# Four-layer graph network: gated, hypergraph, attention and mesh message passing

A Trainium2 kernel in raw Bass, and a series of changes to it. Each change is traced through the code, then its result is given.

The kernel first sorts the edges by node block into two lists, each of `T` = 880 tiles of 128 edges. Seven passes then walk a list in `PASS_ITERS` = 55 turns of two chunks of eight tiles: the GpSimd queue gathers table rows by indirect DMA into the 16 slots of `rows`, the vector engine builds one-hot matrices, the tensor engine multiplies the two (in the edge pass, the edge activations and the one-hot matrices) into PSUM, and the vector engine adds each result to `acc` at the offset of the tile's block number. The scalar engine refills the index ring and, in the attention and edge passes, computes weights or activations. Between passes, node stages work through 26 chunks of 256 nodes held in `x_nm` and `x_fm`. Counting semaphores such as `summed`, `added` and `row_landed` order the engines inside a pass, and `end_stage` is a five-engine barrier between stages.

## The inputs

The reference program's inputs, by name, type and shape:

~~~text
x: float32 [6250, 128]
src: int32 [106250]
dst: int32 [106250]
L0_gnn_lin_w: float32 [128, 128]
L0_gnn_lin_b: float32 [128]
L0_gnn_weight: float32 [3, 128, 128]
L0_gnn_w_ih: float32 [384, 128]
L0_gnn_w_hh: float32 [384, 128]
L0_gnn_b_ih: float32 [384]
L0_gnn_b_hh: float32 [384]
L1_gnn_hyperedge_weight: float32 [6250]
L1_gnn_W: float32 [128, 128]
L1_gnn_b: float32 [128]
L1_gnn_gamma: float32 [128]
L1_gnn_beta: float32 [128]
L2_gnn_kernel: float32 [128, 128]
L2_gnn_kernel1: float32 [128, 128]
L2_gnn_kernel2: float32 [128, 128]
L2_gnn_gamma: float32 [128]
L2_gnn_beta: float32 [128]
L3_gnn_We1: float32 [256, 128]
L3_gnn_be1: float32 [128]
L3_gnn_We2: float32 [128, 128]
L3_gnn_be2: float32 [128]
L3_gnn_Wn1: float32 [256, 128]
L3_gnn_bn1: float32 [128]
L3_gnn_Wn2: float32 [128, 128]
L3_gnn_bn2: float32 [128]
~~~

## The kernel

This version passes the check below. Parts that the changes do not touch are left out, as marked.

~~~python
from contextlib import ExitStack
import concourse.bass as bass
from concourse import mybir
F32 = mybir.dt.float32
I32 = mybir.dt.int32
I16 = mybir.dt.int16
U8 = mybir.dt.uint8
ALU = mybir.AluOpType
ACT = mybir.ActivationFunctionType
AX_X = mybir.AxisListType.X
P = 128
N = 6250
E = 106250
NB = (N + P - 1) // P
NBP = 52
NP = NBP * P
CB = 2
CN = CB * P
NODE_ITERS = NP // (2 * CN)
EC = 832
E_FULL = E // EC
E_REST = E - E_FULL * EC
CH = 8
T = -(-((E + NB * (P - 1)) // P) // (2 * CH)) * 2 * CH
PASS_ITERS = T // (2 * CH)
TP = T + 2 * CH
W = 132
SC = 16
SCATTER_ITERS = EC // (2 * SC)
PAD_NODE = 63 * P
PAD_LOCAL = 255
MASKB = 128
ST = 250
NST = N // ST
EPS = 1e-5
GRU_LAYERS = 3
class Count:
    def __init__(self, sem, base):
        self.sem, self.base = sem, base
def wait(eng, sem, value):
    if isinstance(value, int) and value <= 0:
        return
    if isinstance(sem, Count):
        eng.wait_ge(sem.sem, value + sem.base)
    else:
        eng.wait_ge(sem, value)
def turns(eng, count, body):
    body(0)
    with eng.Fori(1, count) as i:
        body(i)
def gnn(nc, d):
    ctx = ExitStack()
    with ctx:
        def sb(name, shape, dt=F32):
            return ctx.enter_context(nc.sbuf_tensor(name, shape, dt))
        def sem(name):
            return ctx.enter_context(nc.semaphore(name))
        def dram(name, shape, dt=F32):
            return nc.dram_tensor(name, shape, dt, kind="Internal").ap()
# ... lines 60 to 65 left out
        local = [sb(f"local{k}", [P, TP]) for k in range(2)]
        block_of = [sb(f"block_of{k}", [P, T], I16) for k in range(2)]
        rows = sb("rows", [P, 2 * CH, W])
        onehot = sb("onehot", [P, 2 * CH, P])
# ... lines 70 to 87 left out
        ps = ctx.enter_context(nc.psum_tensor("ps", [P, 8, 512], F32))
        acc_nm = acc[:, :].rearrange("p (b w) -> p b w", w=W)
        stage_nm = stage[:, :].rearrange("p (b w) -> p b w", w=W)
        stage_rows = stage[:, 0:NP].rearrange("p (b f) -> p b f", f=P)
        w_comb = w_late[:, 0:9 * P].rearrange("p (l m) -> p l m", l=3)
# ... lines 93 to 102 left out
        packed = [acc[:, (6 + k) * EC:(7 + k) * EC].bitcast(I32) for k in range(2)]
        mask = big[:, 0:NB * EC // 4].bitcast(U8).rearrange("p (b c) -> p b c", c=EC)
        m0 = NB * EC // 4
        blk_f = big[:, m0:m0 + EC]
        pos = x_fm[:, 0:EC]
# ... lines 108 to 111 left out
        diag = big[:, m0 + EC + 2 * MASKB:m0 + EC + 3 * MASKB]
        tiny = big[:, m0 + EC + 3 * MASKB:m0 + EC + 3 * MASKB + 8]
        tiny_i = big[:, m0 + EC + 3 * MASKB + 8:m0 + EC + 3 * MASKB + 16].bitcast(I32)
        tile_iota = x_fm[:, 4 * EC:4 * EC + T]
        tile_ge = x_fm[:, 4 * EC + T:4 * EC + 2 * T]
        sel_blocks = x_fm[:, 4 * EC + 2 * T:4 * EC + 2 * T + P]
        assert 4 * EC + 2 * T + P <= NP
        trash = stage[:, 16 * P:16 * P + EC - E_REST].bitcast(I32)
        fill = stage[:, 20 * P:20 * P + T].bitcast(I32)
        h0_slots = m0 + EC + 3 * MASKB + 16
        assert h0_slots + 6 * CN <= 2 * NP
        list_in = stage[:, 0:T].bitcast(I32)
        raw_w = stage[:, 0:10 * P].rearrange("p (m f) -> p m f", f=P)
        tr_w = stage[:, 10 * P:16 * P].rearrange("p (m f) -> p m f", f=P)
        edge_list = [dram(f"edge_list{k}", (P * T + EC, 1), I32) for k in range(2)]
        widths = [P, P, P, P + 1, P + 1, P + 3, P]
        table = [dram(f"table{p}", (NP, w)) for p, w in enumerate(widths)]
        degree_row = dram("degree_row", (NP, 1))
        stage_end = sem("stage_end")
        boundary = {}
        def end_stage(eng, nc_eng):
            boundary[eng] = boundary.get(eng, 0) + 1
            nc_eng.drain().then_inc(stage_end, 1)
            eng.wait_ge(stage_end, 5 * boundary[eng])
        row_landed = [sem(f"row_landed{s}") for s in range(2 * CH)]
        rows_opened = sem("rows_opened")
        made = {}
        def S(name):
            if name not in made:
                made[name] = sem(name)
            return made[name]
        NC = 2 * NODE_ITERS
        moves = {"idx_ready": TP // CH, "summed": T, "added": T, "hot_ready": T // CH + 1, "acc_zero": 1,
# ... lines 145 to 147 left out
        def Q(name, p):
            before = p
            if name == "hot_ready":
                before = sum(m != "att" for m in MODES[:p])
            return Count(S(name), moves.get(name, 0) * before)
        LISTS = [0, 0, 0, 0, 1, 1, 0]
        MODES = ["fm", "fm", "fm", "nm", "nm", "att", "edge"]
        def cslice(c):
            return bass.ds(c * CN, CN)
        def bslice(c):
            return bass.ds(c * CB, CB)
        ring_ohT = stage[:, 0:CH * P].rearrange("p (t e) -> p t e", e=P)
        ring_e = stage[:, CH * P:3 * CH * P].rearrange("p (t e) -> p t e", e=P)
        u1_rows = big[:, 0:NP]
        u2_rows = big[:, NP:2 * NP]
        q_nm = big[:, 0:NP]
        block_regs = {}
        def tile_blocks(eng, k, c):
            if eng not in block_regs:
                block_regs[eng] = [eng.alloc_register(f"block{u}") for u in range(CH)]
            eng.load(block_regs[eng], block_of[k][0:1, bass.ds(CH * c, CH)])
            return [eng.snap(r, min_val=0, max_val=NB - 1) for r in block_regs[eng]]
        def groups(w):
            per = 512 // w
            return [(g, range(g * per, min((g + 1) * per, CH))) for g in range(-(-CH // per))]
        def psum_sum(h, u, w):
            per = 512 // w
            return ps[:, h * -(-CH // per) + u // per, (u % per) * w:(u % per + 1) * w]
        def pass_pool(p, pool):
            idx_ready, summed = Q("idx_ready", p), Q("summed", p)
            def body(i):
                for h in range(2):
                    wait(pool, idx_ready, 2 * i + h + 1)
                    pool.sem_inc(rows_opened, 1)
                    if not isinstance(i, int):
                        wait(pool, summed, 2 * CH * i + CH * h - CH)
                        pool.sem_inc(rows_opened, 1)
                    for u in range(CH):
                        s = h * CH + u
                        nc.gpsimd.indirect_dma_start(
                            rows[:, s, 0:widths[p]], None, table[p][0:N, :],
                            bass.IndirectOffsetOnAxis(idx_ring[:, s:s + 1], 0),
                        ).then_inc(row_landed[s], 16)
            turns(pool, PASS_ITERS, body)
        def pass_act(p, act):
            k, mode = LISTS[p], MODES[p]
            idx_ready, summed = Q("idx_ready", p), Q("summed", p)
            for h in range(2):
                nc.scalar.copy(idx_ring[:, h * CH:(h + 1) * CH],
                               gather_idx[k][:, h * CH:(h + 1) * CH]).then_inc(idx_ready.sem, 1)
            def body(i):
                for h in range(2):
                    c = 2 * i + h
                    if mode == "att":
                        blk = tile_blocks(act, k, c)
                        for u in range(CH):
                            s = h * CH + u
                            wait(act, row_landed[s], 16 * (PASS_ITERS * p + i + 1))
                            nc.scalar.activation(onehot[:, s, :], u1_rows[:, bass.ds(blk[u] * P, P)],
                                                 ACT.Copy, scale=rows[:, s, 129:130]
                                                 ).then_inc(Q("scaled", p).sem, 1)
                    if mode == "edge":
                        for g in range(2):
                            wait(act, Q("flipped", p), 2 * c + g + 1)
                            nc.scalar.copy(ring_ohT[:, 4 * g:4 * g + 4, :].rearrange("p t e -> p (t e)"), ps[:, 4 + g, :]
                                           ).then_inc(Q("flip_copied", p).sem, 1)
                        for g in range(2):
                            wait(act, Q("edge_pre", p), 2 * c + g + 1)
                            nc.scalar.activation(ring_e[:, h * CH + 4 * g:h * CH + 4 * g + 4, :]
                                                 .rearrange("p t e -> p (t e)"), ps[:, 6 + g, :], ACT.Relu
                                                 ).then_inc(Q("edge_act", p).sem, 1)
                    wait(act, summed, CH * c + CH)
                    nc.scalar.copy(idx_ring[:, h * CH:(h + 1) * CH],
                                   gather_idx[k][:, bass.ds(CH * (c + 2), CH)]).then_inc(idx_ready.sem, 1)
            turns(act, PASS_ITERS, body)
        def pass_pe(p, pe):
            k, mode = LISTS[p], MODES[p]
            w = P if mode in ("fm", "edge") else P + 1
            hot_ready, summed, added = Q("weighted" if MODES[p] == "att" else "hot_ready", p), Q("summed", p), Q("added", p)
            def body(i):
                for h in range(2):
                    c = 2 * i + h
                    if mode == "edge":
                        blk = tile_blocks(pe, k, c)
                        wait(pe, hot_ready, c + 1)
                        for g in range(2):
                            wait(pe, Q("flip_copied", p), 2 * (c - 1) + g + 1)
                            for u in range(4):
                                last = nc.tensor.transpose(ps[:, 4 + g, u * P:(u + 1) * P],
                                                           onehot[:, h * CH + 4 * g + u, :], ident[:, :])
                            last.then_inc(Q("flipped", p).sem, 1)
                        for g in range(2):
                            wait(pe, Q("edge_act", p), 2 * (c - 1) + g + 1)
                            wait(pe, Q("flip_copied", p), 2 * c + g + 1)
                            for u in range(4):
                                s = h * CH + 4 * g + u
                                out = ps[:, 6 + g, u * P:(u + 1) * P]
                                wait(pe, row_landed[s], 16 * (PASS_ITERS * p + i + 1))
                                nc.tensor.matmul(out, ident[:, :], rows[:, s, 0:P], start=True, stop=False,
                                                 skip_group_check=True)
                                last = nc.tensor.matmul(out, ring_ohT[:, 4 * g + u, :],
                                                        q_nm[:, bass.ds(blk[4 * g + u] * P, P)],
                                                        start=False, stop=True, skip_group_check=True)
                            last.then_inc(Q("edge_pre", p).sem, 1)
                    elif mode != "att":
                        wait(pe, hot_ready, c + 1)
                    for g, tiles in groups(w):
                        wait(pe, added, CH * (c - 2) + tiles[-1] + 1)
                        if mode == "edge":
                            wait(pe, Q("edge_act", p), 2 * c + g + 1)
                        for u in tiles:
                            s = h * CH + u
                            if mode == "edge":
                                lhs, rhs = ring_e[:, s, :], onehot[:, s, :]
                            else:
                                wait(pe, row_landed[s], 16 * (PASS_ITERS * p + i + 1))
                                if mode == "fm":
                                    lhs, rhs = rows[:, s, 0:P], onehot[:, s, :]
                                elif mode == "nm":
                                    lhs, rhs = onehot[:, s, :], rows[:, s, 0:w]
                                else:
                                    wait(pe, hot_ready, CH * c + u + 1)
                                    lhs, rhs = ring_e[:, s, :], rows[:, s, 0:w]
                            nc.tensor.matmul(psum_sum(h, u, w), lhs, rhs, start=True, stop=True,
                                             skip_group_check=True).then_inc(summed.sem, 1)
            turns(pe, PASS_ITERS, body)
        def pass_dve(p, dve):
            k, mode = LISTS[p], MODES[p]
            w = P if mode in ("fm", "edge") else P + 1
            stride = P if mode in ("fm", "edge") else W
            hot_ready, summed, added = Q("weighted" if MODES[p] == "att" else "hot_ready", p), Q("summed", p), Q("added", p)
            nc.vector.memset(acc[:, :], 0.0).then_inc(Q("acc_zero", p).sem, 1)
            wait(dve, Q("acc_zero", p), 1)
            def hots(c, h):
                nc.vector.tensor_tensor(
                    onehot[:, h * CH:(h + 1) * CH, :],
                    iota[:, :].unsqueeze(1).to_broadcast([P, CH, P]),
                    local[k][:, bass.ds(CH * c, CH)].unsqueeze(2).to_broadcast([P, CH, P]),
                    ALU.is_equal).then_inc(hot_ready.sem, 1)
            if mode != "att":
                hots(0, 0)
            def body(i):
                for h in range(2):
                    c = 2 * i + h
                    blk = tile_blocks(dve, k, c)
                    if mode != "att":
                        hots(c + 1, 1 - h)
                    else:
                        for u in range(CH):
                            s = h * CH + u
                            wait(dve, Q("scaled", p), CH * c + u + 1)
                            nc.vector.scalar_tensor_tensor(
                                ring_e[:, s, :], u2_rows[:, bass.ds(blk[u] * P, P)], rows[:, s, 130:131],
                                onehot[:, s, :], ALU.mult, ALU.max).then_inc(Q("weighed", p).sem, 1)
                        for u in range(CH):
                            s = h * CH + u
                            wait(dve, Q("weighed", p), CH * c + u + 1)
                            nc.vector.scalar_tensor_tensor(
                                ring_e[:, s, :], iota[:, :], local[k][:, bass.ds(CH * c + u, 1)],
                                ring_e[:, s, :], ALU.is_equal, ALU.mult).then_inc(hot_ready.sem, 1)
                    for g, tiles in groups(w):
                        wait(dve, summed, CH * c + tiles[-1] + 1)
                        for u in tiles:
                            dst = acc[:, bass.ds(blk[u] * stride, w)]
                            wait(dve, added, CH * c + u)
                            nc.vector.tensor_tensor(dst, psum_sum(h, u, w), dst, ALU.add).then_inc(added.sem, 1)
            turns(dve, PASS_ITERS, body)
        def tslot(s):
            return ps[:, 4 + s, 0:CN]
        def flip_pe(tag, pe, src, c, s, ready):
            taken, done = (Q("flip_taken_gru", tag), Q("flip_done_gru", tag)) if isinstance(tag, int) else \
# ... lines 319 to 324 left out
        def cut_dve(tag, dve, c, s, slot):
            wait(dve, S("flip_done" + tag), c - 1)
            nc.vector.tensor_copy(slot, x_nm[:, bslice(c), :].rearrange("p b f -> p (b f)")).then_inc(S("cut" + tag), 1)
        class Steps:
            def __init__(self, eng, name, per_chunk, base=0):
                self.eng, self.sem, self.per, self.c, self.n = eng, S(name), per_chunk, 0, 0
                self.base = base
            def chunk(self, c):
                self.c, self.n = c, 0
            def __call__(self, ins):
                self.n += 1
                ins.then_inc(self.sem, 1)
                self.eng.wait_ge(self.sem, self.c * self.per + self.n + self.base)
        chained = []
        def chain(dve):
            if not chained:
                chained.append(Steps(dve, "dve_chain", 0))
            return chained[0]
        def hold(eng):
            eng.sem_inc(S("held"), 1)
        def stats_dve(tag, dve, c, steps):
            hold(dve)
            for b in range(CB):
                nc.vector.bn_stats(st6[:, 0, b, :], x_nm[:, bass.ds(c * CB + b, 1), :]
                                   .rearrange("p b f -> p (b f)")).then_inc(steps.sem, 1)
                steps.n += 1
            dve.wait_ge(steps.sem, steps.c * steps.per + steps.n + steps.base)
            hold(dve)
            for b in range(CB):
                nc.vector.bn_aggr(mv_chunk[:, b, :], st6[:, 0, b, :]).then_inc(steps.sem, 1)
                steps.n += 1
            dve.wait_ge(steps.sem, steps.c * steps.per + steps.n + steps.base)
            nc.vector.tensor_copy(mv[:, bslice(c), :], mv_chunk[:, :, :])
        def norm_dve(tag, dve):
# ... lines 359 to 364 left out
            def body(i):
                for s in range(2 * CB):
                    b = i * 2 * CB + s
                    blk = x_nm[:, bass.ds(b, 1), :].rearrange("p b f -> p (b f)")
                    nc.vector.tensor_scalar(blk, blk, small[:, 2, bass.ds(b, 1)], small[:, 1, bass.ds(b, 1)],
                                            ALU.subtract, ALU.mult).then_inc(S("normed" + tag), 1)
            turns(dve, NODE_ITERS, body)
        def norm_act(tag, act):
            act.wait_ge(S("norm_var" + tag), 1)
            nc.scalar.activation(small[:, 1, :], small[:, 0, :], ACT.Sqrt).then_inc(S("norm_std" + tag), 1)
        def store_norm_sp(tag, sp, dst):
            def body(i):
                sp.wait_ge(S("normed" + tag), (i + 1) * 2 * CB)
                sp.dma_start(dst[bass.ds(i * 2 * CN, 2 * CN), 0:P].rearrange("(b p) f -> p b f", p=P),
                             x_nm[:, bass.ds(i * 2 * CB, 2 * CB), :]).then_inc(S("stored" + tag), 16)
# ... lines 380 to 390 left out
        def batch_dve(tag, dve, src, gamma, beta, scale, shift):
            one = chain(dve)
            for n in range(NST):
                last = nc.vector.bn_stats(bst[:, n, :], src[:, n * ST:(n + 1) * ST])
            one(last)
            one(nc.vector.bn_aggr(bmv[:, :], bst[:, :, :].rearrange("p n s -> p (n s)")))
            nc.vector.tensor_scalar(bmv[:, 1:2], bmv[:, 1:2], EPS, None, ALU.add).then_inc(S("batch_var" + tag), 1)
            dve.wait_ge(S("batch_std" + tag), 1)
            one(nc.vector.reciprocal(scale, scale))
            one(nc.vector.tensor_tensor(scale, scale, gamma, ALU.mult))
            one(nc.vector.tensor_tensor(shift, bmv[:, 0:1], scale, ALU.mult))
            one(nc.vector.tensor_tensor(shift, beta, shift, ALU.subtract))
        def batch_act(tag, act, scale):
            act.wait_ge(S("batch_var" + tag), 1)
            nc.scalar.activation(scale, bmv[:, 1:2], ACT.Sqrt).then_inc(S("batch_std" + tag), 1)
        LIN_B, B_R, B_Z, B_IN, B_HN, HY_B, HY_G, HY_BE, AT_G, AT_BE, N1_B, SCALE, SHIFT = range(13)
        def col(j):
            return cols[:, j:j + 1]
        def vec(ap):
            return ap.rearrange("(p a) -> p a", a=1)
        def tmp(j, s):
            return big[:, NP + (2 * j + s) * CN:NP + (2 * j + s + 1) * CN]
        def tmp_h0(j, s):
            return big[:, h0_slots + (2 * j + s) * CN:h0_slots + (2 * j + s + 1) * CN]
        def tmp_acc(j, s):
            return acc[:, (2 * j + s) * CN:(2 * j + s + 1) * CN]
        block = ctx.enter_context(nc.Block())
        @block.sync
        def _(sp):
# ... lines 420 to 438 left out
            sp.wait_ge(S("x_zero"), 1)
            sp.dma_start(x_nm[:, 0:NB - 1, :], d["x"][0:(NB - 1) * P, :].rearrange("(b p) f -> p b f", p=P)).then_inc(S("x_in"), 16)
            sp.dma_start(x_nm[0:N - (NB - 1) * P, NB - 1, :], d["x"][(NB - 1) * P:N, :]).then_inc(S("x_in"), 16)
            sp.wait_ge(S("consts"), 1)
            sp.dma_start(table[3][:, P:P + 1].rearrange("(b p) f -> p (b f)", p=P), ones[:, 0:NBP],
# ... lines 444 to 454 left out
            def h0_out(i):
                sp.wait_ge(S("h0_staged"), 2 * i + 2)
                sp.dma_start(table[0][bass.ds(i * 2 * CN, 2 * CN), :].rearrange("(b p) f -> p b f", p=P),
                             stage_rows[:, bass.ds(i * 2 * CB, 2 * CB), :]).then_inc(S("h0_stored"), 16)
# ... lines 459 to 471 left out
                    def rows_out(i, p=p):
                        wait(sp, Q("flip_taken_gru", p), 2 * i + 2)
                        sp.dma_start(table[p + 1][bass.ds(i * 2 * CN, 2 * CN), :].rearrange("(b p) f -> p b f", p=P),
                                     stage_rows[:, bass.ds(i * 2 * CB, 2 * CB), :]).then_inc(Q("stored_gru", p).sem, 16)
# ... lines 476 to 492 left out
            def hyper_out(i):
                sp.wait_ge(S("hyper_scaled"), (i + 1) * 2 * CB)
                sp.dma_start(table[4][bass.ds(i * 2 * CN, 2 * CN), 0:P].rearrange("(b p) f -> p b f", p=P),
                             stage_rows[:, bass.ds(i * 2 * CB, 2 * CB), :]).then_inc(S("hyper_stored"), 16)
            turns(sp, NODE_ITERS, hyper_out)
            sp.wait_ge(S("hyper_stored"), 16 * NODE_ITERS)
            sp.wait_ge(S("degree_out"), 16)
            end_stage(sp, nc.sync)
            end_stage(sp, nc.sync)
            end_stage(sp, nc.sync)
            end_stage(sp, nc.sync)
            end_stage(sp, nc.sync)
            end_stage(sp, nc.sync)
            end_stage(sp, nc.sync)
            sp.wait_ge(S("score_cols"), 1)
            def att_out(i):
                sp.dma_start(table[5][bass.ds(i * 2 * CN, 2 * CN), :].rearrange("(b p) f -> p b f", p=P),
                             stage_nm[:, bass.ds(i * 2 * CB, 2 * CB), 0:P + 3]).then_inc(S("att_stored"), 16)
            turns(sp, NODE_ITERS, att_out)
            sp.wait_ge(S("att_stored"), 16 * NODE_ITERS)
            end_stage(sp, nc.sync)
            end_stage(sp, nc.sync)
            end_stage(sp, nc.sync)
            end_stage(sp, nc.sync)
            def edge_out(i):
                sp.wait_ge(S("p_staged"), 2 * i + 2)
                sp.dma_start(table[6][bass.ds(i * 2 * CN, 2 * CN), :].rearrange("(b p) f -> p b f", p=P),
                             stage_rows[:, bass.ds(i * 2 * CB, 2 * CB), :]).then_inc(S("p_stored"), 16)
            turns(sp, NODE_ITERS, edge_out)
            sp.wait_ge(S("p_stored"), 16 * NODE_ITERS)
            end_stage(sp, nc.sync)
            end_stage(sp, nc.sync)
            sp.dma_start(stage[0:1, 0:NP], degree_row.rearrange("(a n) o -> a (n o)", a=1)).then_inc(S("degree_in"), 16)
            end_stage(sp, nc.sync)
            full = NB - 1
            for n in range(full // (2 * CB)):
                sp.wait_ge(S("normed_ln3"), (n + 1) * 2 * CB)
                sp.dma_start(d["out"][n * 2 * CN:(n + 1) * 2 * CN, :].rearrange("(b p) f -> p b f", p=P),
                             x_nm[:, n * 2 * CB:(n + 1) * 2 * CB, :]).then_inc(S("out_stored"), 16)
            sp.wait_ge(S("normed_ln3"), NB)
            sp.dma_start(d["out"][full * P:N, :], x_nm[0:N - full * P, full, :]).then_inc(S("out_stored"), 16)
            sp.wait_ge(S("out_stored"), 16 * (full // (2 * CB) + 1))
            end_stage(sp, nc.sync)
        @block.gpsimd
        def _(pool):
            step = Steps(pool, "const_steps", 0)
# ... lines 539 to 546 left out
            step(nc.gpsimd.affine_select(out=sel_blocks, in_=sel_blocks, compare_op=ALU.is_ge, fill=0.0,
                                         base=NB - 1, pattern=[[0, P]], channel_multiplier=-1))
            step(nc.gpsimd.iota(iota[:, :], pattern=[[1, P]], base=0, channel_multiplier=0,
                                allow_small_or_imprecise_dtypes=True))
# ... lines 551 to 556 left out
                def body(i, k=k):
                    for h in range(2):
                        pool.wait_ge(S("ring_filled"), 2 * (SCATTER_ITERS * k + i) + h + 1)
                        pool.sem_inc(rows_opened, 1)
                        for u in range(SC):
                            s = h * SC + u
                            nc.gpsimd.indirect_dma_start(
                                edge_list[k], bass.IndirectOffsetOnAxis(idx_ring[:, s:s + 1], 0),
                                val_ring[:, s:s + 1], None).then_inc(S(f"scattered{h}"), 16)
# ... lines 566 to 578 left out
        def _(act):
# ... lines 580 to 582 left out
                def body(i, k=k, first=False):
                    for h in range(2):
                        if not first:
                            act.wait_ge(S(f"scattered{h}"), 16 * SC * (SCATTER_ITERS * k + i))
                        c = 2 * i + h
                        nc.scalar.copy(idx_ring[:, h * SC:(h + 1) * SC], slot_addr[k][:, bass.ds(SC * c, SC)])\
                            .then_inc(S("ring_idx"), 1)
                        act.wait_ge(S("ring_idx"), 2 * SCATTER_ITERS * k + c + 1)
                        nc.scalar.copy(val_ring[:, h * SC:(h + 1) * SC], packed[k][:, bass.ds(SC * c, SC)])\
                            .then_inc(S("ring_filled"), 1)
# ... lines 593 to 641 left out
            def hyper_relu(i):
                for s in range(2):
                    c = 2 * i + s
                    wait(act, S("flip_done_hr"), c - 1)
                    nc.scalar.activation(tmp(0, s), big[:, cslice(c)], ACT.Relu,
                                         bias=col(SHIFT), scale=col(SCALE)).then_inc(S("hy_relu"), 1)
# ... lines 648 to 652 left out
                def body(i):
                    for s in range(2):
                        c = 2 * i + s
                        act.wait_ge(S("flip_done" + tag), c + 1)
                        nc.scalar.copy(x_fm[:, cslice(c)], tslot(s)).then_inc(S("flip_taken" + tag), 1)
# ... lines 658 to 661 left out
            def scores(i):
                for s in range(2):
                    c = 2 * i + s
                    act.wait_ge(S("s_ready"), c + 1)
                    nc.scalar.activation(u1_rows[:, cslice(c)], ps[:, 2 + s, 0:CN], ACT.Tanh).then_inc(S("act_sc"), 1)
                    nc.scalar.activation(small[:, 4, bslice(c)], ps[:, 2 + s, CN:CN + CB], ACT.Tanh).then_inc(S("act_sc"), 1)
                    nc.scalar.copy(stage_nm[:, bslice(c), 0:P],
                                   tslot(s).rearrange("p (b f) -> p b f", f=P)).then_inc(S("s_taken"), 1)
            turns(act, NODE_ITERS, scores)
            act.wait_ge(S("act_sc"), 4 * NODE_ITERS)
            nc.scalar.activation(u2_rows, u1_rows, ACT.Exp, scale=0.01).then_inc(S("act_exp"), 1)
            nc.scalar.activation(stage_nm[:, :, P + 1], small[:, 4, :], ACT.Exp).then_inc(S("act_exp"), 1)
            nc.scalar.activation(stage_nm[:, :, P + 2], small[:, 4, :], ACT.Exp, scale=0.01).then_inc(S("act_exp"), 1)
            act.wait_ge(S("act_exp"), 3)
            nc.scalar.activation(u1_rows, u1_rows, ACT.Exp).then_inc(S("act_exp"), 1)
# ... lines 677 to 722 left out
        def _(pe):
            pe.wait_ge(S("consts"), 1)
            for k in range(2):
# ... lines 726 to 732 left out
                for j in range(2):
                    last = nc.tensor.matmul(ps[:, 3 + j, 0:T // 2], sel_blocks,
                                            tile_ge[:, j * (T // 2):(j + 1) * (T // 2)], start=True, stop=True)
                last.then_inc(S("tile_blocks"), 1)
                if k == 0:
                    pe.wait_ge(S("weights_in"), 80)
# ... lines 739 to 765 left out
                def flip_new(c, s, p=p):
                    flip_pe(p, pe, tmp(6, s), c, s, Q("h_ready", p))
# ... lines 768 to 802 left out
            def hyper_rows(i):
                for s in range(2):
                    c = 2 * i + s
                    flip_pe("_hr", pe, tmp(0, s), c, s, S("hy_relu"))
# ... lines 807 to 809 left out
            def to_fm(i):
                for s in range(2):
                    c = 2 * i + s
                    flip_pe("_x2", pe, tmp(0, s), c, s, S("cut_x2"))
            turns(pe, NODE_ITERS, to_fm)
            end_stage(pe, nc.tensor)
            def scores(i):
                for s in range(2):
                    c = 2 * i + s
                    pe.wait_ge(S("xn_ready"), c + 1)
                    for j in range(2):
                        last = nc.tensor.matmul(ps[:, s, j * CN:(j + 1) * CN], w_att[:, (1 + j) * P:(2 + j) * P],
                                                tmp_acc(0, s), start=True, stop=True)
                    last.then_inc(S("sc_ready"), 1)
                    wait(pe, S("s_taken"), c - 1)
                    for b in range(CB):
                        nc.tensor.matmul(ps[:, 4 + s, b * P:(b + 1) * P], tmp_acc(0, s)[:, b * P:(b + 1) * P],
                                         w_att[:, 0:P], start=True, stop=True)
                    pe.wait_ge(S("sc_prod"), c + 1)
                    nc.tensor.matmul(ps[:, 2 + s, 0:CN], ones[:, :], tmp_acc(1, s), start=True, stop=True)
                    for b in range(CB):
                        last = nc.tensor.matmul(ps[:, 2 + s, CN + b:CN + b + 1],
                                                tmp_acc(2, s)[:, b * P:(b + 1) * P], ones[:, 0:1],
                                                start=True, stop=True)
                    last.then_inc(S("s_ready"), 1)
# ... lines 835 to 857 left out
            def node_mlp(i):
                for s in range(2):
# ... lines 860 to 869 left out
                    pe.wait_ge(S("hid_copied"), c + 1)
                    wait(pe, S("mesh_added"), c - 1)
                    for b in range(CB):
                        nc.tensor.matmul(ps[:, 4 + s, b * P:(b + 1) * P], tmp(1, s)[:, b * P:(b + 1) * P], w_n2,
# ... lines 874 to 881 left out
        def _(dve):
# ... lines 883 to 892 left out
            for k in range(2):
# ... lines 894 to 898 left out
                with dve.Fori(0, NB) as b:
                    nc.vector.tensor_scalar(mask[:, bass.ds(b, 1), :].rearrange("p b c -> p (b c)"), blk_f,
                                            iota[:, bass.ds(b, 1)], None, ALU.is_equal, ALU.add,
                                            accum_out=count_b[:, bass.ds(b, 1)]).then_inc(S("masked"), 1)
                dve.wait_ge(S("masked"), NB * (k + 1))
                dve.sem_inc(S("counted"), 1)
                dve.wait_ge(S("totals"), k + 1)
# ... lines 906 to 913 left out
                step(nc.vector.tensor_copy(base, ps[:, 2, 0:MASKB]))
                dve.wait_ge(S("tile_blocks"), k + 1)
                for j in range(2):
                    nc.vector.tensor_copy(block_of[k][:, j * (T // 2):(j + 1) * (T // 2)], ps[:, 3 + j, 0:T // 2])
                step(nc.vector.memset(pos, 0.0))
                with dve.Fori(0, NB) as b:
                    m = mask[:, bass.ds(b, 1), :].rearrange("p b c -> p (b c)")
                    nc.vector.tensor_tensor_scan(scan[:, 0, :], ones_row, m, base[:, bass.ds(b, 1)],
                                                 ALU.mult, ALU.add).then_inc(S("scanned"), 1)
                    dve.wait_ge(S("scanned"), 3 * (NB * k + b) + 1)
                    nc.vector.tensor_tensor(scan[:, 1, :], scan[:, 0, :], m, ALU.mult).then_inc(S("scanned"), 1)
                    dve.wait_ge(S("scanned"), 3 * (NB * k + b) + 2)
                    nc.vector.tensor_tensor(pos, pos, scan[:, 1, :], ALU.add).then_inc(S("scanned"), 1)
                dve.wait_ge(S("scanned"), 3 * NB * (k + 1))
                step(nc.vector.tensor_scalar(tmp_int, pos, -1.0, None, ALU.add))
                step(nc.vector.tensor_scalar(loc_int, tmp_int, P - 1, None, ALU.bitwise_and))
# ... lines 930 to 975 left out
            for p in range(GRU_LAYERS):
# ... lines 977 to 981 left out
                def residual(c, s, p=p, stat=stat):
                    stat.chunk(c)
                    blk = x_nm[:, bslice(c), :].rearrange("p b f -> p (b f)")
                    wait(dve, Q("flip_done_gru", p), c + 1)
                    nc.vector.tensor_tensor(blk, blk, tslot(s), ALU.add).then_inc(Q("flip_taken_gru", p).sem, 1)
                    wait(dve, Q("flip_taken_gru", p), c + 1)
                    stats_dve("", dve, c, stat)
                def gru(i, p=p, steps=steps, last_layer=last_layer):
                    for s in range(2):
# ... lines 991 to 996 left out
                        nc.vector.tensor_tensor(tmp(2, s), tmp(4, s), ps[:, 2 + s, 0:CN], ALU.add)\
                            .then_inc(Q("n_in", p).sem, 1)
                        if last_layer and not (isinstance(i, int) and s == 0):
                            residual(c - 1, 1 - s)
                        wait(dve, Q("n_ready", p), c + 1)
                        steps(nc.vector.tensor_tensor(tmp(5, s), x_fm[:, cslice(c)], tmp(3, s), ALU.subtract))
                        steps(nc.vector.tensor_tensor(tmp(5, s), tmp(5, s), tmp(1, s), ALU.mult))
                        wait(dve, Q("flip_done_gru", p), c - 1)
                        if not last_layer:
                            wait(dve, Q("h_kept", p), c - 1)
                        nc.vector.tensor_tensor(tmp(6, s), tmp(5, s), tmp(3, s), ALU.add).then_inc(Q("h_ready", p).sem, 1)
                turns(dve, NODE_ITERS, gru)
                if last_layer:
# ... lines 1010 to 1017 left out
            def hyper_scale(i):
                for s in range(2 * CB):
                    b = i * 2 * CB + s
                    nc.vector.tensor_scalar(stage_rows[:, bass.ds(b, 1), :].rearrange("p b f -> p (b f)"),
                                            acc_nm[:, bass.ds(b, 1), 0:P].rearrange("p b f -> p (b f)"),
                                            small[:, 1, bass.ds(b, 1)], None, ALU.mult).then_inc(S("hyper_scaled"), 1)
            turns(dve, NODE_ITERS, hyper_scale)
            end_stage(dve, nc.vector)
# ... lines 1026 to 1028 left out
            def node_scale(i):
                for s in range(2):
                    c = 2 * i + s
                    wait(dve, S("flip_done_hy"), c - 1)
                    for b in range(CB):
                        last = nc.vector.tensor_scalar(tmp(0, s)[:, b * P:(b + 1) * P],
                                                       acc_nm[:, bass.ds(c * CB + b, 1), 0:P].rearrange("p b f -> p (b f)"),
                                                       small[:, 1, bass.ds(c * CB + b, 1)], None, ALU.mult)
                    last.then_inc(S("hy_scaled"), 1)
            turns(dve, NODE_ITERS, node_scale)
# ... lines 1039 to 1042 left out
            def hyper_residual(i):
                for s in range(2):
                    c = 2 * i + s
                    stat.chunk(c)
                    blk = x_nm[:, bslice(c), :].rearrange("p b f -> p (b f)")
                    dve.wait_ge(S("flip_done_hr"), c + 1)
                    nc.vector.tensor_tensor(blk, blk, tslot(s), ALU.add).then_inc(S("flip_taken_hr"), 1)
                    dve.wait_ge(S("flip_taken_hr"), c + 1)
                    stats_dve("", dve, c, stat)
            turns(dve, NODE_ITERS, hyper_residual)
            end_stage(dve, nc.vector)
            norm_dve("_ln1", dve)
            end_stage(dve, nc.vector)
            def cut_x2(i):
                for s in range(2):
                    cut_dve("_x2", dve, 2 * i + s, s, tmp(0, s))
            turns(dve, NODE_ITERS, cut_x2)
            dve.wait_ge(S("flip_taken_x2"), 2 * NODE_ITERS)
            batch_dve("_at", dve, x_fm, col(AT_G), col(AT_BE), col(SCALE), col(SHIFT))
            end_stage(dve, nc.vector)
            nc.vector.memset(stage_nm[:, :, P], 1.0)
            def scores(i):
                for s in range(2):
                    c = 2 * i + s
                    wait(dve, S("s_ready"), c - 1)
                    nc.vector.tensor_scalar(tmp_acc(0, s), x_fm[:, cslice(c)], col(SCALE), col(SHIFT), ALU.mult, ALU.add)\
                        .then_inc(S("xn_ready"), 1)
                    dve.wait_ge(S("xn_ready"), c + 1)
                    dve.wait_ge(S("sc_ready"), c + 1)
                    nc.vector.tensor_tensor(tmp_acc(1, s), ps[:, s, 0:CN], tmp_acc(0, s), ALU.mult)
                    nc.vector.tensor_tensor(tmp_acc(2, s), ps[:, s, CN:2 * CN], tmp_acc(0, s), ALU.mult)\
                        .then_inc(S("sc_prod"), 1)
            turns(dve, NODE_ITERS, scores)
            end_stage(dve, nc.vector)
            dve.sem_inc(S("score_cols"), 1)
            end_stage(dve, nc.vector)
            pass_dve(5, dve)
# ... lines 1080 to 1084 left out
            def att_residual(i):
                for s in range(2):
                    c = 2 * i + s
                    stat2.chunk(c)
                    blk = x_nm[:, bslice(c), :].rearrange("p b f -> p (b f)")
                    dve.wait_ge(S("at_relu"), (c + 1) * CB)
                    nc.vector.tensor_tensor(blk, blk, x_fm[:, s * CN:(s + 1) * CN], ALU.add).then_inc(S("at_added"), 1)
                    dve.wait_ge(S("at_added"), c + 1)
                    stats_dve("", dve, c, stat2)
# ... lines 1094 to 1097 left out
            def edge_halves(i):
                for s in range(2):
# ... lines 1100 to 1104 left out
                    nc.vector.tensor_tensor(q_nm[:, cslice(c)].rearrange("p (b f) -> p b f", b=CB),
                                            ps[:, s, :].rearrange("p (b h f) -> p b h f", b=CB, h=2)[:, :, 1, :],
                                            be1_rows.unsqueeze(1).to_broadcast([P, CB, P]), ALU.add)\
                        .then_inc(S("q_taken"), 1)
            turns(dve, NODE_ITERS, edge_halves)
            end_stage(dve, nc.vector)
            pass_dve(6, dve)
            end_stage(dve, nc.vector)
            stat3 = Steps(dve, "mesh_stats", 2 * CB)
            def mesh_residual(i):
                for s in range(2):
                    c = 2 * i + s
                    stat3.chunk(c)
                    blk = x_nm[:, bslice(c), :].rearrange("p b f -> p (b f)")
                    dve.wait_ge(S("mesh_ready"), c + 1)
                    nc.vector.scalar_tensor_tensor(blk, blk, 2.0, ps[:, 4 + s, 0:CN], ALU.mult, ALU.add)\
                        .then_inc(S("mesh_added"), 1)
                    dve.wait_ge(S("mesh_added"), c + 1)
                    stats_dve("", dve, c, stat3)
            turns(dve, NODE_ITERS, mesh_residual)
            end_stage(dve, nc.vector)
            norm_dve("_ln3", dve)
            end_stage(dve, nc.vector)
_INS = ["x", "src", "dst", "L0_gnn_lin_w", "L0_gnn_lin_b", "L0_gnn_weight", "L0_gnn_w_ih", "L0_gnn_w_hh",
        "L0_gnn_b_ih", "L0_gnn_b_hh", "L1_gnn_hyperedge_weight", "L1_gnn_W", "L1_gnn_b", "L1_gnn_gamma",
        "L1_gnn_beta", "L2_gnn_kernel", "L2_gnn_kernel1", "L2_gnn_kernel2", "L2_gnn_gamma", "L2_gnn_beta",
        "L3_gnn_We1", "L3_gnn_be1", "L3_gnn_We2", "L3_gnn_be2", "L3_gnn_Wn1", "L3_gnn_bn1", "L3_gnn_Wn2",
        "L3_gnn_bn2"]
def kernel(**inputs):
    import numpy as np
    import concourse.bacc as bacc
    from concourse.bass_utils import run_bass_kernel_spmd
    nc = bacc.Bacc("TRN2", target_bir_lowering=False, num_devices=1)
    arrays = {name: np.ascontiguousarray(inputs[name]) for name in _INS}
    d = {name: nc.dram_tensor(name, a.shape, mybir.dt.from_np(a.dtype), kind="ExternalInput").ap()
         for name, a in arrays.items()}
    d["out"] = nc.dram_tensor("out", (N, P), F32, kind="ExternalOutput").ap()
    gnn(nc, d)
    return run_bass_kernel_spmd(nc, [arrays], core_ids=[0]).results[0]["out"]
~~~

## The check

Each version is built for the chip and then run in the instruction-level simulator with its race detector on. The run must end, and the outputs must be finite and agree with the reference within bounds. A version can fail by a data race (a PSUM bank conflict among them), a semaphore race, a deadlock, NaN or inf, wrong values, a read of memory that it has not written, or a refusal by the build. The simulator fills memory that was never written with NaN and refuses most reads of bytes that still belong to an earlier tile.

## Change 1, to the kernel above

~~~diff
--- before.py
+++ after.py
@@ -161,12 +161,6 @@
         u1_rows = big[:, 0:NP]
         u2_rows = big[:, NP:2 * NP]
         q_nm = big[:, 0:NP]
-        block_regs = {}
-        def tile_blocks(eng, k, c):
-            if eng not in block_regs:
-                block_regs[eng] = [eng.alloc_register(f"block{u}") for u in range(CH)]
-            eng.load(block_regs[eng], block_of[k][0:1, bass.ds(CH * c, CH)])
-            return [eng.snap(r, min_val=0, max_val=NB - 1) for r in block_regs[eng]]
         def groups(w):
             per = 512 // w
             return [(g, range(g * per, min((g + 1) * per, CH))) for g in range(-(-CH // per))]
@@ -199,7 +193,8 @@
                 for h in range(2):
                     c = 2 * i + h
                     if mode == "att":
-                        blk = tile_blocks(act, k, c)
+                        blk = [act.value_load(block_of[k][0:1, bass.ds(CH * c + u, 1)], min_val=0,
+                                              max_val=NB - 1) for u in range(CH)]
                         for u in range(CH):
                             s = h * CH + u
                             wait(act, row_landed[s], 16 * (PASS_ITERS * p + i + 1))
@@ -228,7 +223,8 @@
                 for h in range(2):
                     c = 2 * i + h
                     if mode == "edge":
-                        blk = tile_blocks(pe, k, c)
+                        blk = [pe.value_load(block_of[k][0:1, bass.ds(CH * c + u, 1)], min_val=0,
+                                             max_val=NB - 1) for u in range(CH)]
                         wait(pe, hot_ready, c + 1)
                         for g in range(2):
                             wait(pe, Q("flip_copied", p), 2 * (c - 1) + g + 1)
@@ -289,7 +285,8 @@
             def body(i):
                 for h in range(2):
                     c = 2 * i + h
-                    blk = tile_blocks(dve, k, c)
+                    blk = [dve.value_load(block_of[k][0:1, bass.ds(CH * c + u, 1)], min_val=0,
+                                          max_val=NB - 1) for u in range(CH)]
                     if mode != "att":
                         hots(c + 1, 1 - h)
                     else:
@@ -1117,8 +1114,7 @@
                     stat3.chunk(c)
                     blk = x_nm[:, bslice(c), :].rearrange("p b f -> p (b f)")
                     dve.wait_ge(S("mesh_ready"), c + 1)
-                    nc.vector.scalar_tensor_tensor(blk, blk, 2.0, ps[:, 4 + s, 0:CN], ALU.mult, ALU.add)\
-                        .then_inc(S("mesh_added"), 1)
+                    nc.vector.tensor_tensor(blk, blk, ps[:, 4 + s, 0:CN], ALU.add).then_inc(S("mesh_added"), 1)
                     dve.wait_ge(S("mesh_added"), c + 1)
                     stats_dve("", dve, c, stat3)
             turns(dve, NODE_ITERS, mesh_residual)
~~~

`pass_act`, `pass_pe` and `pass_dve` now read each block number with its own `value_load` instead of the shared `tile_blocks`, and `mesh_residual` adds `x_nm` to the PSUM result once instead of twice. Two things are to be checked: whether the registers taken by every traced `value_load` fit each engine, and whether the reference's last layer needs `x_nm` with the weight that `mesh_residual` gives it.

`pass_dve` is traced for seven passes, each with `body(0)` and a `Fori` body of two halves with eight loads: 7 * 2 * 2 * 8 = 224 calls. `pass_act` traces 32 in the one "att" pass and `pass_pe` 32 in the one "edge" pass. `bacc.Bacc` allocates registers, and `blk` is rebuilt in every half, so at most eight block values live together, as many as `alloc_register` held per engine. The registers fit.

With x for `blk` and m for `ps[:, 4 + s, 0:CN]`, the kernel above writes 2x + m. The new `tensor_tensor` writes x + m, in all 26 chunks. `stats_dve` takes its statistics from that sum, `norm_dve("_ln3", dve)` subtracts and multiplies per node, and SP stores `x_nm` into `d["out"]`.

Normalising removes a common factor but not a changed ratio: x + m normalises like 2x + 2m, which doubles the share of m. The sum 2x + m is the one that agrees with the reference. The matmul with `w_n2` makes m, which is no multiple of x, so the stored rows hold wrong values.

Verdict: it gives wrong values.

Result: the version gave wrong values.

~~~text
output 0 (6250, 128): relative error 3.186e-01 (under 2e-2 is asked for); farthest at (4375, 33): 1.2513984441757202 for 3.064762830734253
~~~

## Change 2, to the kernel above

~~~diff
--- before.py
+++ after.py
@@ -161,12 +161,6 @@
         u1_rows = big[:, 0:NP]
         u2_rows = big[:, NP:2 * NP]
         q_nm = big[:, 0:NP]
-        block_regs = {}
-        def tile_blocks(eng, k, c):
-            if eng not in block_regs:
-                block_regs[eng] = [eng.alloc_register(f"block{u}") for u in range(CH)]
-            eng.load(block_regs[eng], block_of[k][0:1, bass.ds(CH * c, CH)])
-            return [eng.snap(r, min_val=0, max_val=NB - 1) for r in block_regs[eng]]
         def groups(w):
             per = 512 // w
             return [(g, range(g * per, min((g + 1) * per, CH))) for g in range(-(-CH // per))]
@@ -199,7 +193,8 @@
                 for h in range(2):
                     c = 2 * i + h
                     if mode == "att":
-                        blk = tile_blocks(act, k, c)
+                        blk = [act.value_load(block_of[k][0:1, bass.ds(CH * c + u, 1)], min_val=0,
+                                              max_val=NB - 1) for u in range(CH)]
                         for u in range(CH):
                             s = h * CH + u
                             wait(act, row_landed[s], 16 * (PASS_ITERS * p + i + 1))
@@ -228,7 +223,8 @@
                 for h in range(2):
                     c = 2 * i + h
                     if mode == "edge":
-                        blk = tile_blocks(pe, k, c)
+                        blk = [pe.value_load(block_of[k][0:1, bass.ds(CH * c + u, 1)], min_val=0,
+                                             max_val=NB - 1) for u in range(CH)]
                         wait(pe, hot_ready, c + 1)
                         for g in range(2):
                             wait(pe, Q("flip_copied", p), 2 * (c - 1) + g + 1)
@@ -289,7 +285,8 @@
             def body(i):
                 for h in range(2):
                     c = 2 * i + h
-                    blk = tile_blocks(dve, k, c)
+                    blk = [dve.value_load(block_of[k][0:1, bass.ds(CH * c + u, 1)], min_val=0,
+                                          max_val=NB - 1) for u in range(CH)]
                     if mode != "att":
                         hots(c + 1, 1 - h)
                     else:
@@ -1061,6 +1058,7 @@
             batch_dve("_at", dve, x_fm, col(AT_G), col(AT_BE), col(SCALE), col(SHIFT))
             end_stage(dve, nc.vector)
             nc.vector.memset(stage_nm[:, :, P], 1.0)
+            nc.vector.memset(stage_nm[:, :, P + 3], 0.0)
             def scores(i):
                 for s in range(2):
                     c = 2 * i + s
~~~

`pass_act`, `pass_pe` and `pass_dve` now read each block number with its own `value_load` instead of `tile_blocks`, and the vector engine also zeroes column `P + 3` of `stage_nm`. Two things are to be checked: whether the registers of all traced `value_load` calls fit each engine across its passes, and whether the new `memset` stays inside `stage_nm` and overlaps no unordered access.

`pass_dve` traces 7 * 2 * 2 * 8 = 224 `value_load` calls; `pass_act` and `pass_pe` trace 32 each, since "att" and "edge" stand once in `MODES`. `bacc.Bacc` allocates registers, and each half rebuilds `blk` and reads it only within that half. Eight values live at once, as many as `block0` to `block7`, which no engine allocates any more. The registers fit.

`W` is 132, so column `P + 3` = 131 is the last of each block's row in `stage_nm`. In this stage the scalar engine writes columns 0 to 127, 129 and 130, and the other `memset` writes column 128. `att_out` reads `0:P + 3`, which ends at column 130. No byte is shared with these.

The `end_stage(dve, nc.vector)` directly before the two `memset` lines waits for `5 * boundary[eng]`, so earlier stages are over; SP awaited `hyper_out` through `hyper_stored`. The next `end_stage` puts its increment on a drain, which the Trainium skill (PSUM — Partial Sum Buffer) says waits for a fully idle engine. The new write is therefore finished before `ring_e` reuses `stage` in pass 5.

Verdict: it passes the check.

Result: the version passed the check.

## Change 3, to the kernel above

~~~diff
--- before.py
+++ after.py
@@ -199,7 +199,8 @@
                 for h in range(2):
                     c = 2 * i + h
                     if mode == "att":
-                        blk = tile_blocks(act, k, c)
+                        blk = [act.value_load(block_of[k][0:1, bass.ds(CH * c + u, 1)], min_val=0,
+                                              max_val=NB - 1) for u in range(CH)]
                         for u in range(CH):
                             s = h * CH + u
                             wait(act, row_landed[s], 16 * (PASS_ITERS * p + i + 1))
@@ -289,7 +290,8 @@
             def body(i):
                 for h in range(2):
                     c = 2 * i + h
-                    blk = tile_blocks(dve, k, c)
+                    blk = [dve.value_load(block_of[k][0:1, bass.ds(CH * c + u, 1)], min_val=0,
+                                          max_val=NB - 1) for u in range(CH)]
                     if mode != "att":
                         hots(c + 1, 1 - h)
                     else:
~~~

`pass_act` and `pass_dve` now read each block number with a separate `value_load`, while `pass_pe` keeps `tile_blocks`. Two things are to be checked: whether the registers taken by `value_load` in `pass_dve`, traced for all seven passes, fit the vector engine, and whether each `blk[u]` in `pass_act` still holds its own tile's block when the activation reads `u1_rows`.

`pass_dve` is traced for `p` from 0 to 6. Each trace holds `body(0)` and the `Fori` body, with two halves of eight loads: 7 * 2 * 2 * 8 = 224 calls. `bacc.Bacc` allocates registers, so what counts is how many values live together. `blk` is rebuilt in each half, and its last reader is `dst = acc[:, bass.ds(blk[u] * stride, w)]` in that half. That makes eight live values, as many as `block0` to `block7`, which this engine no longer allocates. They fit.

In `pass_act`, call `u` reads element `CH * c + u` of `block_of[1]`; the highest index is 8 * 109 + 7 = 879, below `T` = 880. The activation for slot `s = h * CH + u` names that same `blk[u]`, and block 48 ends at column 6272 of the 6656 in `u1_rows`.

The next half's loads come after `wait(act, summed, CH * c + CH)`. The matmul that raises `summed` waits for "weighted", which follows "weighed", which follows "scaled", raised by the activation itself. All eight reads of `u1_rows` are thus complete before any value is loaded anew, and each used its own block.

Verdict: it passes the check.

Result: the version passed the check.

## Change 4, on top of change 3

~~~diff
--- before.py
+++ after.py
@@ -229,7 +229,8 @@
                 for h in range(2):
                     c = 2 * i + h
                     if mode == "edge":
-                        blk = tile_blocks(pe, k, c)
+                        blk = [pe.value_load(block_of[k][0:1, bass.ds(CH * c + u, 1)], min_val=0,
+                                             max_val=NB - 1) for u in range(CH)]
                         wait(pe, hot_ready, c + 1)
                         for g in range(2):
                             wait(pe, Q("flip_copied", p), 2 * (c - 1) + g + 1)
@@ -290,8 +291,7 @@
             def body(i):
                 for h in range(2):
                     c = 2 * i + h
-                    blk = [dve.value_load(block_of[k][0:1, bass.ds(CH * c + u, 1)], min_val=0,
-                                          max_val=NB - 1) for u in range(CH)]
+                    blk = tile_blocks(dve, k, c)
                     if mode != "att":
                         hots(c + 1, 1 - h)
                     else:
~~~

`pass_pe` now reads its block numbers with eight `value_load` calls per chunk, and `pass_dve` goes back to `tile_blocks`. Two things are to be checked: whether the values snapped from `block_regs` in `pass_dve` remain those of the current chunk until its last add into `acc`, and whether the registers of all `value_load` calls traced in `pass_pe` fit the tensor engine.

In `pass_dve`, `tile_blocks(dve, k, c)` is called once per half. It loads elements `CH * c` to `CH * c + 7` into eight registers kept under `block_regs[dve]`, and `snap` turns each into a value for this chunk. The tensor engine does not share these registers, because the dictionary is keyed by engine. The next `eng.load` stands behind the eighth add into `acc` in the DVE's own stream, and the Trainium skill (Advanced Engine Details and Errata) describes a sequencer that reads its instructions one after another. Each add also waits for `CH * c + u` on `added`, so the first seven adds are complete by then. Every `dst` therefore names the current chunk's block, as it does in the kernel above, whose `pass_dve` has these same lines and passes.

`pass_pe` reads block numbers only where `mode == "edge"`, which is pass 6 alone. Two bodies, two halves and eight loads give 32 traced calls. `bacc.Bacc` allocates registers, and `blk` is last read by the second group of `q_nm` matmuls in its own half. Eight values live at once, the number that `alloc_register` had reserved on this engine and no longer does. They fit the tensor engine.

Verdict: it passes the check.

Result: the version passed the check.

## Change 5, on top of change 3

~~~diff
--- before.py
+++ after.py
@@ -199,8 +199,7 @@
                 for h in range(2):
                     c = 2 * i + h
                     if mode == "att":
-                        blk = [act.value_load(block_of[k][0:1, bass.ds(CH * c + u, 1)], min_val=0,
-                                              max_val=NB - 1) for u in range(CH)]
+                        blk = tile_blocks(act, k, c)
                         for u in range(CH):
                             s = h * CH + u
                             wait(act, row_landed[s], 16 * (PASS_ITERS * p + i + 1))
~~~

`pass_act` goes back to `tile_blocks` for its block numbers, so that only `pass_dve` still reads them with separate `value_load` calls. Two things are to be checked: whether the values snapped from `block_regs` in `pass_act` stay valid for all eight reads of `u1_rows`, and whether the registers of the `value_load` calls traced over all passes of `pass_dve` fit the vector engine.

`pass_act` calls `tile_blocks(act, k, c)` at the start of each half of the "att" pass. The call loads eight elements of `block_of[1]` into `block_regs[act]`, which no other engine uses, and snaps each one. The eight activations then read `u1_rows` at `blk[0]` to `blk[7]`, each raising "scaled". Before the half ends comes `wait(act, summed, CH * c + CH)`. The matmul behind the last of those counts waits for "weighted" at `CH * c + 8`; the DVE raises it after "weighed" at the same count, and that after "scaled" at the same count. So all eight activations are finished before the next half's load rewrites a register, and the values stay valid.

`pass_dve` traces 7 passes * 2 bodies * 2 halves * 8 = 224 `value_load` calls. Registers are allocated by `bacc.Bacc`, so the live values decide. Within a half, `blk[u]` serves `u2_rows` in the "att" pass and then `dst`; no later half reads it. Eight values live together, and this engine no longer holds `block0` to `block7`, also eight. They fit the vector engine.

Verdict: it passes the check.

Result: the version passed the check.

## Change 6, to the kernel above

~~~diff
--- before.py
+++ after.py
@@ -228,7 +228,8 @@
                 for h in range(2):
                     c = 2 * i + h
                     if mode == "edge":
-                        blk = tile_blocks(pe, k, c)
+                        blk = [pe.value_load(block_of[k][0:1, bass.ds(CH * c + u, 1)], min_val=0,
+                                             max_val=NB - 1) for u in range(CH)]
                         wait(pe, hot_ready, c + 1)
                         for g in range(2):
                             wait(pe, Q("flip_copied", p), 2 * (c - 1) + g + 1)
~~~

`pass_pe` now reads the block numbers of a chunk in the edge pass with eight `value_load` calls, while `pass_act` and `pass_dve` keep `tile_blocks`. Two things are to be checked: whether the registers taken by all `value_load` calls traced in `pass_pe` fit the tensor engine, and whether each `blk[4 * g + u]` holds its own tile's block when the matmul reads `q_nm`.

`MODES` has "edge" only at index 6, so `pass_pe` makes its `value_load` calls in one pass: two bodies, two halves and eight calls give 32. `bacc.Bacc` allocates registers, and each half builds its own `blk`, whose last reader is the second group of `q_nm` matmuls in the same half. At most eight block values live together, as many as the registers `block0` to `block7`, which the tensor engine no longer allocates. They fit.

Call `4 * g + u` reads element `CH * c + 4 * g + u` of `block_of[0]`, at most 879 of 880. The matmul that uses it takes `ring_ohT[:, 4 * g + u, :]`, transposed from `onehot[:, h * CH + 4 * g + u, :]` of that same tile. Block 48 ends at column 6272 of the 6656 in `q_nm`.

Matmuls complete in program order, as the Trainium skill (TensorE: Matmul & The Clock Gate) states, so `edge_pre` at `2 * c + 2` covers both groups. The scalar engine answers with `edge_act`, which PE awaits at `2 * c + g + 1` before its summing matmuls. All eight reads of `q_nm` are done before the next half loads new numbers.

Verdict: it passes the check.

Result: the version passed the check.
